# A change to a kernel

A Trainium2 kernel in Tile for eight cores. Each change is traced through the code before it is run; then its result is given, and at the end why.

## The inputs

From the reference program:

~~~python
kernel_name = 'mk_prb_d1_jaxref_r8_bd8a87'
~~~

The reference program's inputs, by name, type and shape, before any split over the cores:

~~~text
L0_attn_x: bfloat16 [8, 512, 128]
L0_attn_W1q: bfloat16 [128, 128]
L0_attn_b1q: bfloat16 [128]
L0_attn_W2q: bfloat16 [128, 128]
L0_attn_b2q: bfloat16 [128]
L0_attn_W1k: bfloat16 [128, 128]
L0_attn_b1k: bfloat16 [128]
L0_attn_W2k: bfloat16 [128, 128]
L0_attn_b2k: bfloat16 [128]
L0_attn_W1v: bfloat16 [128, 128]
L0_attn_b1v: bfloat16 [128]
L0_attn_W2v: bfloat16 [128, 128]
L0_attn_b2v: bfloat16 [128]
L0_attn_ln_w: bfloat16 [128]
L0_attn_ln_b: bfloat16 [128]
L0_ffn_Ws1: bfloat16 [128, 512]
L0_ffn_bs1: bfloat16 [512]
L0_ffn_Ws2: bfloat16 [256, 128]
L0_ffn_bs2: bfloat16 [128]
L0_ffn_We1: bfloat16 [12, 128, 768]
L0_ffn_be1: bfloat16 [12, 768]
L0_ffn_We2: bfloat16 [12, 384, 128]
L0_ffn_be2: bfloat16 [12, 128]
L0_ffn_Wr: bfloat16 [128, 12]
L0_ffn_br: bfloat16 [12]
~~~

## The kernel

This version passes the check below. Parts that the changes do not touch are left out, as marked.

~~~python
import numpy as np
import concourse.bass as bass
import concourse.replica_groups as rg
from concourse import mybir
from concourse.ap import dram_disjoint_views
from concourse.libnrt import PhysicalAddress
BF = mybir.dt.bfloat16
F32 = mybir.dt.float32
AF = mybir.ActivationFunctionType
OP = mybir.AluOpType
ET = mybir.EngineType
E = 12
C = 128
TAU = 1.5
SCALE = float(1.0 / np.sqrt(np.float32(128 * 256)))
WIN = ((0, 48), (0, 96), (32, 128), (80, 128))
REACH = ((0, 1), (1, 2, 0), (2, 1, 3), (3, 2))
X = 32
def input_shard_spec():
    return {"L0_attn_x": (("core_a", "core_b", "hbm"), None, None)}
def _rank_phys(arm, r):
    return rg.logical_to_physical_core_id(arm.logical - arm.logical % 8 + r, arm.node_id_4)
def kernel(tc, ins, outs):
    nc = tc.nc
    out = outs[0]
    A = {k[len("L0_attn_"):]: v for k, v in ins.items() if k.startswith("L0_attn_")}
    Fn = {k[len("L0_ffn_"):]: v for k, v in ins.items() if k.startswith("L0_ffn_")}
    v, s, g, t_, sy = nc.vector, nc.scalar, nc.gpsimd, nc.tensor, nc.sync
    with (
        tc.sbuf_pool(name="const", bufs=1) as cp,
        tc.sbuf_pool(name="work", bufs=1) as wp,
        tc.sbuf_pool(name="rot", bufs=3) as rp,
        tc.psum_pool(name="ps", bufs=1) as pp,
    ):
        banks = [k % 6 for k in range(12)] + [1, 3, 0, 4, 5, 1, 0, 2, 3, 1, 2, 3, 0, 5, 1, 2, 3, 4, 5, 1, 2, 3, 1, 0, 5, 3, 4, 1, 2, 0, 5, 4, 3, 0, 2, 1, 3, 2, 5, 3, 4, 5, 2, 1, 0, 3, 2, 5, 3, 1]
        taken = []
        def pt(name, shape=(128, 512), dt=F32):
            k = len(taken)
            taken.append(name)
            return pp.tile(list(shape), dt, name=name, tag="bank%d" % (banks[k] if k < len(banks) else k % 6), bufs=1)
        ordered = tc.manual_schedule(engines={ET.PE, ET.Activation, ET.DVE, ET.Pool, ET.SP})
        ordered.__enter__()
        x = cp.tile([128, 4, 128], BF, name="x")
        sy.dma_start(out=x[:].rearrange("p (u j) d -> p u j d", j=2), in_=A["x"][0].rearrange("(u p j) d -> p u j d", p=128, j=2))
        be1 = cp.tile([128, 768], BF, name="be1")
        rows = cp.tile([128, 128], BF, name="rows")
        onesb = cp.tile([128, 128], BF, name="onesb")
        mhalf = cp.tile([128, 4], F32, name="mhalf")
        nones = cp.tile([128, 128], BF, name="nones")
        P1 = wp.tile([128, 6, 128, 2], BF, name="P1")
        P2 = wp.tile([128, 6, 128, 2], BF, name="P2")
        P03 = wp.tile([128, 6, 128, 2], BF, name="P03")
        P = (P03, P1, P2, P03)
# ... lines 54 to 59 left out
        Px = wp.tile([128, 2, 128], BF, name="Px")
        ax = wp.tile([128, 3, 128], BF, name="ax")
        offs = cp.tile([128, 5, E], BF, name="offs")
        thr = cp.tile([128, 9], F32, name="thr")
        BD = cp.tile([128, 4, 128], BF, name="BD")
        wcat = cp.tile([128, 4, 32], BF, name="wcat")
# ... lines 66 to 68 left out
        warm = cp.tile([128, 4], F32, name="warm")
        s.activation(out=warm[:], in_=mhalf[:], func=AF.Gelu)
        s.activation(out=be1[:].rearrange("p (a b) -> p a b", b=128), in_=zero.to_broadcast([128, 6, 128]), func=AF.Copy, scale=0.0)
        R = {n: k for k, n in enumerate(("b1v", "b1q", "b1k", "b2q", "b2k", "b2v", "bs1"))}
        def load_row(eng, n, src):
            k = src[:].shape[0] // 128
            r = R[n]
            eng.dma_start(out=rows[r:r + k, :], in_=src[:].rearrange("(r p) -> r p", p=128))
        Wr = cp.tile([128, E], BF, name="Wr")
        br = cp.tile([128, E], BF, name="br")
        W = {n: cp.tile([128, 128], BF, name=n) for n in ("W1q", "W1k", "W1v", "W2q", "W2k", "W2v")}
# ... lines 80 to 90 left out
        Ws1 = cp.tile([128, 2, 2, 128], BF, name="Ws1")
        sy.dma_start(out=Ws1[:], in_=Fn["Ws1"][:, :].rearrange("d (k j p) -> d k j p", k=2, j=2))
        W1 = cp.tile([128, E, 2, 128, 3], BF, name="W1")
        W2 = cp.tile([128, E, 3, 128], BF, name="W2")
        Ws2 = cp.tile([128, 2, 128], BF, name="Ws2")
        lnw = cp.tile([128, 128], BF, name="lnw")
        def load_w1(a, b):
            sy.dma_start(out=W1[:, a:b], in_=Fn["We1"][a:b].rearrange("e d (k p j) -> d e k p j", k=2, j=3))
        def load_w2(a, b):
            sy.dma_start(out=W2[:, a:b], in_=Fn["We2"][a:b].rearrange("e (p j) d -> p e j d", j=3))
# ... lines 101 to 111 left out
        W1x = cp.tile([128, 2, 128, 3], BF, name="W1x")
        W2x = cp.tile([128, 3, 128], BF, name="W2x")
        idx = wp.tile([128, 8], mybir.dt.uint32, name="idx")
        ident = cp.tile([128, 128], BF, name="ident")
        g.affine_select(out=ident[:], in_=onesb[:], pattern=[[-1, 128]], compare_op=OP.is_equal, fill=0.0, base=0, channel_multiplier=1)
        mle = cp.tile([128, 128], BF, name="mle")
# ... lines 118 to 120 left out
        own = cp.tile([128, 128], BF, name="own")
        v.scalar_tensor_tensor(out=own[:], in0=ident[:], scalar=129.0, in1=mle[:], op0=OP.mult, op1=OP.subtract)
        cen = cp.tile([128, 128], BF, name="cen")
        v.scalar_tensor_tensor(out=cen[:], in0=onesb[:], scalar=-1.0 / 128, in1=ident[:], op0=OP.mult, op1=OP.add)
        dummy = pt("dummy")
        def spin(n):
            for _ in range(n):
                t_.matmul(dummy[:], lhsT=onesb[:], rhs=nones[:].unsqueeze(1).to_broadcast([128, 4, 128]), start=True, stop=True)
        spin(4)
        smp = pt("smp")
        t_.matmul(smp[:, 0:E], lhsT=cen[:], rhs=Wr[:], start=True, stop=True)
        whl = wp.tile([128, 2, E], BF, name="whl")
        s.copy(out=whl[:, 0, :], in_=smp[:, 0:E])
        xTp = pt("xTp", shape=(128, 4, 128), dt=BF)
        for t in range(4):
            t_.transpose(xTp[:, t, :], x[:, t, :], ident[:])
        xT = wp.tile([128, 512], BF, name="xT")
# ... lines 138 to 144 left out
        acc = [pp.tile([128, 2, 128], F32, name="acc%d" % u, tag="acc", bufs=2) for u in range(2)]
        for u in range(2):
            t_.matmul(acc[u][:], lhsT=ident[:], rhs=x[:, 2 * u:2 * u + 2, :], start=True, stop=False)
        spin(1)
        st1 = wp.tile([128, 4, 6], F32, name="st1")
        mv1 = wp.tile([128, 4, 2], F32, name="mv1")
        ve1 = wp.tile([128, 4], F32, name="ve1")
        rstd1 = wp.tile([128, 4], F32, name="rstd1")
        bve = wp.tile([128, 4, E], F32, name="bve")
        def stats_of(u):
            for t in (2 * u, 2 * u + 1):
                v.bn_stats(out=st1[:, t, :], in_=x[:, t, :])
            for t in (2 * u, 2 * u + 1):
                v.bn_aggr(out=mv1[:, t, :], in_=st1[:, t, :])
            hs = slice(2 * u, 2 * u + 2)
            v.tensor_scalar(out=ve1[:, hs], in0=mv1[:, hs, 1], scalar1=1e-5, scalar2=None, op0=OP.add)
            g.tensor_tensor(out=rstd1[:, hs], in0=ve1[:, hs], in1=mhalf[:, hs], op=OP.pow)
        def bve_of(u):
            hs = slice(2 * u, 2 * u + 2)
            v.tensor_tensor(out=bve[:, hs], in0=ve1[:, hs].unsqueeze(2).to_broadcast([128, 2, E]), in1=br[:].unsqueeze(1).to_broadcast([128, 2, E]), op=OP.mult)
# ... lines 165 to 172 left out
        iotaT = cp.tile([128, 512], BF, name="iotaT")
        g.iota(iotaT[:], pattern=[[1, 512]], base=-256, channel_multiplier=0, allow_small_or_imprecise_dtypes=True)
        cat = cp.tile([128, 4, E, 2], BF, name="cat")
        g.iota(cat[:, :, :, 0:1], pattern=[[128, 4], [0, E], [0, 1]], base=-256, channel_multiplier=1, allow_small_or_imprecise_dtypes=True)
        pcol = cp.tile([128, 1], F32, name="pcol")
        g.iota(pcol[:], pattern=[[0, 1]], base=0, channel_multiplier=1, allow_small_or_imprecise_dtypes=True)
        g.tensor_scalar(out=offs[:, 4, :], in0=iotaT[:, 256:256 + E], scalar1=1.0 / 2048, scalar2=None, op0=OP.mult)
        lgp = [pt("lgp%d" % u, shape=(128, 2, E)) for u in range(2)]
# ... lines 181 to 184 left out
        cmpv = cp.tile([128, 2, 128, 2], BF, name="cmpv")
        nmr1 = wp.tile([128, 4], F32, name="nmr1")
        brs = wp.tile([128, 4, E], F32, name="brs")
        z = wp.tile([128, 4, E], F32, name="z")
        m8 = wp.tile([128, 4, 8], F32, name="m8")
        top = wp.tile([128, 4, 2, E], BF, name="top")
        rk = wp.tile([128, 4, E], BF, name="rk")
        dn = wp.tile([128, 2, E], F32, name="dn")
        xn = wp.tile([128, 4, 128], BF, name="xn")
        xnT = wp.tile([128, 512], BF, name="xnT")
        xnTp = [pt("xnTp%d" % u, shape=(128, 2, 128), dt=BF) for u in range(2)]
        M = top[:, :, 1, :]
        def brs_of(u):
            hs = slice(2 * u, 2 * u + 2)
            v.tensor_tensor(out=brs[:, hs], in0=bve[:, hs], in1=rstd1[:, hs].unsqueeze(2).to_broadcast([128, 2, E]), op=OP.mult)
        def nmr_of(u):
            hs = slice(2 * u, 2 * u + 2)
            v.scalar_tensor_tensor(out=nmr1[:, hs], in0=mv1[:, hs, 0], scalar=-1.0, in1=rstd1[:, hs], op0=OP.mult, op1=OP.mult)
        def z_of(u):
            hs = slice(2 * u, 2 * u + 2)
            v.tensor_tensor(out=z[:, hs], in0=lgp[u][:], in1=brs[:, hs], op=OP.add)
        def max_of(u):
            for t in (2 * u, 2 * u + 1):
                v.max(out=m8[:, t, :], in_=z[:, t, :])
        def top_of(u):
            hs = slice(2 * u, 2 * u + 2)
            v.tensor_tensor(out=top[:, hs], in0=z[:, hs].unsqueeze(2).to_broadcast([128, 2, 2, E]), in1=m8[:, hs, 0:2].unsqueeze(3).to_broadcast([128, 2, 2, E]), op=OP.is_ge)
        def xn_of(t):
            s.activation(out=xn[:, t, :], in_=x[:, t, :], func=AF.Identity, bias=nmr1[:, t:t + 1], scale=rstd1[:, t:t + 1])
        def xn_transpose(t):
            t_.transpose(xnTp[t // 2][:, t % 2, :], xn[:, t, :], ident[:])
        def xnT_evac(u):
            s.copy(out=xnT[:, 256 * u:256 * u + 256], in_=xnTp[u][:].rearrange("p t c -> p (t c)"))
        def build_p(t):
            a, b = WIN[t]
            v.tensor_tensor(
                out=P[t][:, :, a:b, :],
                in0=rk[:, t, :].rearrange("p (g e) -> p g e", e=2).unsqueeze(2).to_broadcast([128, 6, b - a, 2]),
                in1=cmpv[:, t // 2, a:b, :].unsqueeze(1).to_broadcast([128, 6, b - a, 2]),
                op=OP.is_equal,
            )
# ... lines 226 to 240 left out
        xn_transpose(0)
        t_.matmul(cda[:], lhsT=own[:], rhs=M[:, 0:2], start=True, stop=False)
        t_.matmul(cda[:, 1], lhsT=nones[:], rhs=M[:, 0], start=False, stop=True)
        xn_transpose(1)
        spin(1)
# ... lines 246 to 250 left out
        cdb = pt("cdb", shape=(128, 2, E))
        t_.matmul(cdb[:], lhsT=own[:], rhs=M[:, 2:4], start=True, stop=False)
        t_.matmul(cdb[:, 0], lhsT=nones[:], rhs=M[:, 3], start=False, stop=True)
        dnp = pt("dnp", shape=(128, 2, E))
        t_.matmul(dnp[:], lhsT=own[:], rhs=M[:, 2:4], start=True, stop=False)
        t_.matmul(dnp[:, 0], lhsT=nones[:], rhs=M[:, 3], start=False, stop=False)
        for k in range(2):
            t_.matmul(dnp[:], lhsT=nones[:], rhs=M[:, k].unsqueeze(1).to_broadcast([128, 2, E]), start=False, stop=k == 1)
        xn_transpose(3)
        cnt = pt("cnt", shape=(128, 5, E))
        t_.matmul(cnt[:], lhsT=onesb[:], rhs=offs[:], start=True, stop=False)
        t_.matmul(cnt[:, 0:2], lhsT=onesb[:], rhs=M[:, 0].unsqueeze(1).to_broadcast([128, 2, E]), start=False, stop=False)
        t_.matmul(cnt[:, 2:4], lhsT=onesb[:], rhs=M[:, 3].unsqueeze(1).to_broadcast([128, 2, E]), start=False, stop=False)
# ... lines 264 to 273 left out
        dz = wp.tile([128, 4], F32, name="dz")
        g.tensor_tensor(out=dz[:], in0=m8[:, :, 0], in1=m8[:, :, 1], op=OP.subtract)
        dr = wp.tile([128, 4], F32, name="dr")
        g.tensor_tensor(out=dr[:], in0=dz[:], in1=rstd1[:], op=OP.mult)
        msk = cp.tile([128, 2, 2, 128], BF, name="msk")
        g.tensor_copy(out=msk[:, 0], in_=mle[:].unsqueeze(1).to_broadcast([128, 2, 128]))
        g.tensor_tensor(out=msk[:, 1, 0, :], in0=mle[:], in1=ident[:], op=OP.subtract)
        th = wp.tile([128, 4], F32, name="th")
        s.activation(out=th[:], in_=dr[:], func=AF.Tanh, scale=0.5 / TAU)
        cnts = wp.tile([128, 5, E], F32, name="cnts")
        s.copy(out=cnts[:], in_=cnt[:])
        btp = pt("btp", shape=(128, 16), dt=BF)
        t_.transpose(btp[:], rows[0:16, :], ident[0:16, 0:16])
        bcol = wp.tile([128, 16], F32, name="bcol")
        s.copy(out=bcol[:], in_=btp[:])
        becol = wp.tile([128, 6, E], F32, name="becol")
        w2 = wp.tile([128, 4], F32, name="w2")
        g.tensor_scalar(out=w2[:], in0=th[:], scalar1=-0.5, scalar2=0.5, op0=OP.mult, op1=OP.add)
        e1t = wp.tile([128, 4, E], F32, name="e1t")
        g.tensor_tensor(out=e1t[:], in0=top[:, :, 0, :], in1=th[:].unsqueeze(2).to_broadcast([128, 4, E]), op=OP.mult)
        mw = wp.tile([128, 4, E], F32, name="mw")
# ... lines 295 to 298 left out
        b2vb = wp.tile([128, 1], BF, name="b2vb")
        g.tensor_copy(out=b2vb[:], in_=bcol[:, R["b2v"]:R["b2v"] + 1])
        bqs = wp.tile([128, 1], F32, name="bqs")
        g.tensor_scalar(out=bqs[:], in0=bcol[:, R["b2q"]:R["b2q"] + 1], scalar1=SCALE, scalar2=None, op0=OP.mult)
        g.tensor_copy(out=msk[:, 1, 1, :], in_=mle[:])
        def bc(n, k=0):
            return bcol[:, R[n] + k:R[n] + k + 1]
        hps, hT = {}, {}
        bep = {}
        def be_columns():
            bep[0] = pt("bep", shape=(128, 6, E))
            b1 = be1[:].rearrange("e (k p j) -> e k p j", k=2, j=3)
            for k in range(2):
                for j in range(3):
                    t_.matmul(bep[0][:, 3 * k + j, :], lhsT=b1[:, k, :, j], rhs=ident[:, 0:E], start=True, stop=True)
        def be_evac():
            s.copy(out=becol[:], in_=bep[0][:])
        def hid(n):
            hps[n] = pt("h" + n)
            hid_half(n, 0)
        def hid_half(n, u):
            t_.matmul(hps[n][:, 256 * u:256 * u + 256], lhsT=W["W1" + n][:], rhs=xnT[:, 256 * u:256 * u + 256], start=True, stop=True)
        def hid_gelu(n):
            hT[n] = wp.tile([128, 512], BF, name="hT" + n)
            s.activation(out=hT[n][:], in_=hps[n][:], func=AF.Gelu, bias=bc("b1" + n))
        xg = wp.tile([128, E, C], BF, name="xg")
        xgp = {}
        def gather(ch, ts):
            if ch not in xgp:
                xgp[ch] = pt("xgp%d" % ch, shape=(128, 6, 32, 2))
            need = REACH[ch]
            for t in ts:
                a, b = max(WIN[t][0], 32 * ch), min(WIN[t][1], 32 * ch + 32)
                o = xgp[ch][:, :, a - 32 * ch:b - 32 * ch, :]
                t_.matmul(o, lhsT=xn[:, t, :], rhs=P[t][:, :, a:b, :], start=t == need[0], stop=t == need[-1])
        def copy(eng, o, i):
            (eng.copy if eng is s else eng.tensor_copy)(out=o, in_=i)
        def gather_evac(ch, eng):
            copy(eng, xg[:, :, 32 * ch:32 * ch + 32].rearrange("p (g e) c -> p g c e", e=2), xgp[ch][:])
        wTb = {}
        wT = wp.tile([128, 128], BF, name="wT")
        def w_transpose():
            wTb[0] = pt("wTp", shape=(128, 128), dt=BF)
            t_.transpose(wTb[0][:], wcat[:].rearrange("p t e -> p (t e)"), ident[:])
        def w_evac(eng):
            copy(eng, wT[:], wTb[0][:])
        def acc_bias():
            for u in range(2):
                t_.matmul(acc[u][:], lhsT=wT[:], rhs=BD[:, 2 * u:2 * u + 2, :], start=False, stop=False)
        qT = wp.tile([128, 512], BF, name="qT")
        kT = wp.tile([128, 512], BF, name="kT")
        vv = wp.tile([128, 4, 128], BF, name="vv")
        qkv = {}
        cenb = {}
        W2vT = wp.tile([128, 128], BF, name="W2vT")
        W2vc = wp.tile([128, 128], BF, name="W2vc")
        def wv_transpose():
            cenb[0] = pt("wvT", shape=(128, 128), dt=BF)
            t_.transpose(cenb[0][:], W["W2v"][:], ident[:])
        def wv_tevac(eng):
            copy(eng, W2vT[:], cenb[0][:])
        def wv_center():
            cenb[1] = pt("wvc", shape=(128, 128))
            t_.matmul(cenb[1][:], lhsT=W2vT[:], rhs=cen[:], start=True, stop=True)
        def wv_evac(eng):
            copy(eng, W2vc[:], cenb[1][:])
        def v_mm():
            vps = qkv["v"] = pt("vps")
            t_.matmul(vps[:], lhsT=b2vb[:].to_broadcast([128, 128]), rhs=cen[:].unsqueeze(1).to_broadcast([128, 4, 128]), start=True, stop=False)
            for t in range(4):
                t_.matmul(vps[:, t * 128:(t + 1) * 128], lhsT=hT["v"][:, t * 128:(t + 1) * 128], rhs=W2vc[:], start=False, stop=t == 3)
        def v_evac(eng):
            copy(eng, vv[:].rearrange("p t d -> p (t d)"), qkv["v"][:])
        def qk_mm(n):
            qkv[n] = pt(n + "ps")
            t_.matmul(qkv[n][:], lhsT=W["W2" + n][:], rhs=hT[n][:], start=True, stop=True)
        def q_evac(eng):
            if eng is s:
                s.activation(out=qT[:], in_=qkv["q"][:], func=AF.Identity, bias=bqs[:], scale=SCALE)
            else:
                v.tensor_scalar(out=qT[:], in0=qkv["q"][:], scalar1=SCALE, scalar2=bqs[:], op0=OP.mult, op1=OP.add)
        def k_evac(eng):
            if eng is s:
                s.activation(out=kT[:], in_=qkv["k"][:], func=AF.Identity, bias=bc("b2k"))
            else:
                v.tensor_scalar(out=kT[:], in0=qkv["k"][:], scalar1=bc("b2k"), scalar2=None, op0=OP.add)
        tkb = {}
        def slots(es):
            if not tkb:
                tkb[0] = pt("tkp", shape=(128, E, 2, 2))
            for e in es:
                o = tkb[0][:, e]
                for t in (1, 2):
                    t_.matmul(o, lhsT=P[t][:, e // 2, :, e % 2], rhs=cat[:, t, e, :].unsqueeze(1).to_broadcast([128, 2, 2]), start=t == 1, stop=False)
                t_.matmul(o, lhsT=P03[:, e // 2, :, e % 2], rhs=cat[:, 0::3, e, :], start=False, stop=True)
        def slots_evac(h, eng):
            ps = slice(64 * h, 64 * h + 64)
            copy(eng, tk[ps], tkb[0][ps, :, h, :])
        tk = wp.tile([128, E, 2], F32, name="tk")
        hg, ha, gg, ac, y, PT = {}, {}, {}, {}, {}, {}
        def Hg(e):
            hg[e] = pt("hg", shape=(128, 3, C))
            for j in range(3):
                t_.matmul(hg[e][:, j, :], lhsT=W1[:, e, 1, :, j], rhs=xg[:, e, :], start=True, stop=True)
        def Ha(e):
            ha[e] = pt("ha", shape=(128, 4, C))
            for j in range(3):
                t_.matmul(ha[e][:, j, :], lhsT=W1[:, e, 0, :, j], rhs=xg[:, e, :], start=True, stop=True)
        def G(e, j):
            if e not in gg:
                gg[e] = rp.tile([128, 3, C], BF, name="gg", bufs=4)
            s.activation(out=gg[e][:, j, :], in_=hg[e][:, j, :], func=AF.Gelu, bias=becol[:, 3 + j, e:e + 1])
        def Mu(e, j):
            if e not in ac:
                ac[e] = rp.tile([128, 3, C], BF, name="ac", bufs=4)
            v.scalar_tensor_tensor(out=ac[e][:, j, :], in0=ha[e][:, j, :], scalar=becol[:, j, e:e + 1], in1=gg[e][:, j, :], op0=OP.add, op1=OP.mult)
        def Y(e):
            yp = ha[e][:, 3, :]
            for j in range(3):
                t_.matmul(yp, lhsT=ac[e][:, j, :], rhs=W2[:, e, j, :], start=j == 0, stop=j == 2)
        def weigh(eng, o, i, w):
            if eng is s:
                s.activation(out=o, in_=i, func=AF.Copy, scale=w)
            else:
                v.tensor_scalar(out=o, in0=i, scalar1=w, scalar2=None, op0=OP.mult)
        def Ye(e, eng):
            y[e] = wp.tile([128, 128], BF, name="y%d" % e)
            weigh(eng, y[e][:], ha[e][:, 3, :], tk[:, e, 1:2])
        def T(e, eng):
            PT[e] = wp.tile([128, 512], BF, name="PT%d" % e)
            eng.tensor_scalar(out=PT[e][:], in0=iotaT[:], scalar1=tk[:, e, 0:1], scalar2=None, op0=OP.is_equal)
        def Co(e, u, stop):
            for j in range(2):
                t = 2 * u + j
                t_.matmul(acc[u][:, j, :], lhsT=PT[e][:, t * 128:(t + 1) * 128], rhs=y[e][:], start=False, stop=stop and j == 1)
        ST, scp = {}, {}
        def score(j):
            n = 512 - 256 * (j // 2)
            scp[j] = pt("sc%d" % j)
            t_.matmul(scp[j][:, 0:n], lhsT=kT[:, j * 128:(j + 1) * 128], rhs=qT[:, 512 - n:], start=True, stop=True)
        def score_mask(j):
            ST[j] = wp.tile([128, 512 - 256 * (j // 2)], BF, name="ST%d" % j)
            v.tensor_tensor(out=ST[j][:, 0:256], in0=scp[j][:, 0:256], in1=msk[:, j % 2].rearrange("p a b -> p (a b)"), op=OP.mult)
        def score_rest(j, eng):
            copy(eng, ST[j][:, 256:512], scp[j][:, 256:512])
        sq2 = wp.tile([128, 128], BF, name="sq2")
        ss2 = wp.tile([128, 4], F32, name="ss2")
        ve2 = wp.tile([128, 4], F32, name="ve2")
        ow = wp.tile([128, 4, 128], BF, name="ow")
        on = wp.tile([128, 4, 128], BF, name="on")
        rstd2 = wp.tile([128, 4], F32, name="rstd2")
        ops = {}
        def attend():
            ops[0] = pt("ops")
            for i in range(4):
                js = range(2) if i < 2 else range(4)
                for j in js:
                    o = (i - 2 * (j // 2)) * 128
                    t_.matmul(ops[0][:, i * 128:(i + 1) * 128], lhsT=ST[j][:, o:o + 128], rhs=vv[:, j, :], start=j == 0, stop=j == js[-1])
        def ln2_square(t, eng):
            i = ops[0][:, t * 128:(t + 1) * 128]
            s.activation(out=sq2[:], in_=i, func=AF.Square, accum_out=ss2[:, t:t + 1])
        def ln2_rstd():
            g.tensor_scalar(out=ve2[:], in0=ss2[:], scalar1=1.0 / 128, scalar2=1e-5, op0=OP.mult, op1=OP.add)
            g.tensor_tensor(out=rstd2[:], in0=ve2[:], in1=mhalf[:], op=OP.pow)
        def ln2_norm(t, eng):
            weigh(eng, on[:, t, :], ops[0][:, t * 128:(t + 1) * 128], rstd2[:, t:t + 1])
        def ln2_weigh(u):
            hs = slice(2 * u, 2 * u + 2)
            g.tensor_tensor(out=ow[:, hs], in0=on[:, hs], in1=lnw[:].unsqueeze(1).to_broadcast([128, 2, 128]), op=OP.mult)
        def ln2_add(u):
            t_.matmul(acc[u][:], lhsT=ident[:], rhs=ow[:, 2 * u:2 * u + 2], start=False, stop=False)
        xp = {}
        mm = wp.tile([128, 16], F32, name="mm")
        over = wp.tile([128, 9], F32, name="over")
        flag = wp.tile([128, 1], F32, name="flag")
        idxf = wp.tile([128, 1], F32, name="idxf")
        oh = wp.tile([128, E], BF, name="oh")
        eqx = wp.tile([128, 1], BF, name="eqx")
        moh = wp.tile([128, 2, E], BF, name="moh")
        zz = wp.tile([128, 2, 3, E], F32, name="zz")
        rw = wp.tile([128, 2, 3], BF, name="rw")
        xgx = wp.tile([128, X], BF, name="xgx")
        tkx = wp.tile([128, 2], F32, name="tkx")
        gx = wp.tile([128, 3, X], BF, name="gx")
        yx = wp.tile([128, 128], BF, name="yx")
        PTx = wp.tile([128, 512], BF, name="PTx")
        def fullest(k):
            if k == 0:
                v.max(out=mm[:, 0:8], in_=cnts[:, 4])
            if k == 1:
                v.max_index(out=idx[:], in_max=mm[:, 0:8], in_values=cnts[:, 4])
            if k == 2:
                v.max(out=mm[:, 8:16], in_=cnts[:, 0:4].rearrange("p a e -> p (a e)"))
            if k == 3:
                v.scalar_tensor_tensor(out=over[:], in0=mm[:, 0:9], scalar=1.0, in1=thr[:], op0=OP.mult, op1=OP.is_gt, accum_out=flag[:])
        def x_load():
            reg = nc.values_load(idx[0:1, 0:1], engines=[ET.SP], min_val=0, max_val=E - 1)
            sy.dma_start(out=W1x[:], in_=Fn["We1"][bass.ds(reg, 1)].rearrange("e d (k p j) -> d (e k) p j", k=2, j=3))
            sy.dma_start(out=W2x[:], in_=Fn["We2"][bass.ds(reg, 1)].rearrange("e (p j) d -> p (e j) d", j=3))
        def x_pick():
            g.tensor_copy(out=idxf[:], in_=idx[:, 0:1])
            g.tensor_scalar(out=oh[:], in0=iotaT[:, 256:256 + E], scalar1=idxf[:], scalar2=None, op0=OP.is_equal)
            g.tensor_tensor(out=moh[:], in0=M[:, 2:4], in1=oh[:].unsqueeze(1).to_broadcast([128, 2, E]), op=OP.mult)
            g.tensor_scalar(out=eqx[:], in0=pcol[:], scalar1=idxf[:], scalar2=None, op0=OP.is_equal)
            for t in range(2):
                g.tensor_tensor(out=zz[:, t, 0:2], in0=cat[:, 2 + t].rearrange("p e k -> p k e"), in1=oh[:].unsqueeze(1).to_broadcast([128, 2, E]), op=OP.mult)
        def x_place(k):
            if k == 0:
                v.scalar_tensor_tensor(out=zz[:, :, 2], in0=dn[:], scalar=1.0, in1=moh[:], op0=OP.subtract, op1=OP.mult)
            if k == 1:
                with nc.allow_low_precision("one term of each sum is not 0"):
                    v.tensor_reduce(out=rw[:], in_=zz[:], axis=mybir.AxisListType.X, op=OP.add)
            if k == 2:
                v.tensor_tensor(out=Px[:, :, 0:X], in0=iotaT[:, 256 - X:256].unsqueeze(1).to_broadcast([128, 2, X]), in1=rw[:, :, 2].unsqueeze(2).to_broadcast([128, 2, X]), op=OP.is_equal)
        def x_gather():
            b = xp["g"] = pt("xpg", shape=(128, X + 2))
            for t in range(2):
                t_.matmul(b[:, 0:X], lhsT=xn[:, 2 + t, :], rhs=Px[:, t, 0:X], start=t == 0, stop=t == 1)
            for t in range(2):
                t_.matmul(b[:, X:X + 2], lhsT=Px[:, t, :], rhs=rw[:, t, 0:2], start=t == 0, stop=t == 1)
        def x_evac(eng):
            copy(eng, xgx[:], xp["g"][:, 0:X])
            copy(eng, tkx[:], xp["g"][:, X:X + 2])
        def x_hid():
            b = xp["h"] = pt("xph", shape=(128, 6 * X + 128))
            for k in (1, 0):
                for j in range(3):
                    o = b[:, (3 * k + j) * X:(3 * k + j + 1) * X]
                    t_.matmul(o, lhsT=be1[:].rearrange("e (k p j) -> e k p j", k=2, j=3)[:, k, :, j], rhs=eqx[:].to_broadcast([128, X]), start=True, stop=False)
                    t_.matmul(o, lhsT=W1x[:, k, :, j], rhs=xgx[:], start=False, stop=True)
        def x_gelu():
            s.activation(out=gx[:].rearrange("p j c -> p (j c)"), in_=xp["h"][:, 3 * X:6 * X], func=AF.Gelu)
        def x_mul():
            v.tensor_tensor(out=ax[:, :, 0:X], in0=xp["h"][:, 0:3 * X].rearrange("p (j c) -> p j c", j=3), in1=gx[:], op=OP.mult)
        def x_out():
            o = xp["h"][:, 6 * X:]
            for j in range(3):
                t_.matmul(o, lhsT=ax[:, j, :], rhs=W2x[:, j, :], start=j == 0, stop=j == 2)
        def x_yevac(eng):
            weigh(eng, yx[:], xp["h"][:, 6 * X:], tkx[:, 1:2])
        def x_T(eng):
            eng.tensor_scalar(out=PTx[:], in0=iotaT[:], scalar1=tkx[:, 0:1], scalar2=None, op0=OP.is_equal)
        def x_co(u, stop):
            for j in range(2):
                t = 2 * u + j
                t_.matmul(acc[u][:, j, :], lhsT=PTx[:, t * 128:(t + 1) * 128], rhs=yx[:], start=False, stop=stop and j == 1)
        def spill(tail):
            fl = nc.values_load(flag[0:1, 0:1].bitcast(mybir.dt.int32), engines=[ET.PE, ET.Activation, ET.DVE], min_val=0, max_val=2 ** 31 - 1, skip_runtime_bounds_check_because="only compared with 0")
            with tc.If(fl > 0, preferred_fallthrough_block=False) as cmp:
                rest = wp.tile([128, 4, E], F32, name="rest")
                inx = wp.tile([128, 2, 2], F32, name="inx")
                for t, (a, b) in enumerate(WIN):
                    v.tensor_scalar(out=rest[:, t], in0=rk[:, t], scalar1=float(129 - b if t < 2 else a + 1), scalar2=None, op0=OP.is_lt)
                v.tensor_tensor(out=rest[:], in0=rest[:], in1=M, op=OP.mult)
                v.tensor_scalar(out=inx[:, 0], in0=rw[:, :, 2], scalar1=-0.5, scalar2=None, op0=OP.is_lt)
                v.tensor_scalar(out=inx[:, 1], in0=rw[:, :, 2], scalar1=-0.5 - X, scalar2=None, op0=OP.is_gt)
                v.tensor_tensor(out=inx[:, 0], in0=inx[:, 0], in1=inx[:, 1], op=OP.mult)
                ohx = wp.tile([128, 2, E], F32, name="ohx")
                v.tensor_tensor(out=ohx[:], in0=oh[:].unsqueeze(1).to_broadcast([128, 2, E]), in1=inx[:, 0].unsqueeze(2).to_broadcast([128, 2, E]), op=OP.mult)
                v.tensor_tensor(out=rest[:, 2:4], in0=rest[:, 2:4], in1=ohx[:], op=OP.subtract)
                v.tensor_tensor(out=rest[:], in0=rest[:], in1=cat[:, :, :, 1], op=OP.mult)
                fg = wp.tile([128, 512], BF, name="fg")
                fa = wp.tile([128, 3, 512], BF, name="fa")
                fy = wp.tile([128, 4, 128], BF, name="fy")
                for e in range(E):
                    for j in range(3):
                        pg, pa = pt("fpg"), pt("fpa")
                        t_.matmul(pg[:], lhsT=W1[:, e, 1, :, j], rhs=xnT[:], start=True, stop=True)
                        t_.matmul(pa[:], lhsT=W1[:, e, 0, :, j], rhs=xnT[:], start=True, stop=True)
                        s.activation(out=fg[:], in_=pg[:], func=AF.Gelu, bias=becol[:, 3 + j, e:e + 1])
                        v.scalar_tensor_tensor(out=fa[:, j], in0=pa[:], scalar=becol[:, j, e:e + 1], in1=fg[:], op0=OP.add, op1=OP.mult)
                    py = pt("fpy", shape=(128, 4, 128))
                    for t in range(4):
                        for j in range(3):
                            t_.matmul(py[:, t], lhsT=fa[:, j, t * 128:(t + 1) * 128], rhs=W2[:, e, j, :], start=j == 0, stop=j == 2)
                    v.tensor_tensor(out=fy[:], in0=py[:], in1=rest[:, :, e].unsqueeze(2).to_broadcast([128, 4, 128]), op=OP.mult)
                    for u in range(2):
                        t_.matmul(acc[u][:], lhsT=ident[:], rhs=fy[:, 2 * u:2 * u + 2], start=False, stop=False)
                tail()
            with cmp.Else():
                tail()
        shp, sa, sg = {}, {}, {}
        def sh(j, k):
            shp[j, k] = pt("sh%d%d" % (j, k))
            t_.matmul(shp[j, k][:], lhsT=Ws1[:, k, j, :], rhs=xnT[:], start=True, stop=True)
        def sh_gelu(j):
            sg[j] = wp.tile([128, 512], BF, name="sg%d" % j)
            s.activation(out=sg[j][:], in_=shp[j, 1][:], func=AF.Gelu, bias=bc("bs1", 2 + j))
        def sh_mul(j):
            sa[j] = wp.tile([128, 512], BF, name="sa%d" % j)
            v.scalar_tensor_tensor(out=sa[j][:], in0=shp[j, 0][:], scalar=bc("bs1", j), in1=sg[j][:], op0=OP.add, op1=OP.mult)
        def sh_add(j, u):
            for t in (2 * u, 2 * u + 1):
                t_.matmul(acc[u][:, t - 2 * u, :], lhsT=sa[j][:, t * 128:(t + 1) * 128], rhs=Ws2[:, j, :], start=False, stop=False)
        res = [wp.tile([128, 2, 128], BF, name="res%d" % u) for u in range(2)]
        wv_transpose()
        hid("q")
        hid("k")
        hid_half("k", 1)
        wv_tevac(s)
        hid_half("q", 1)
        hid("v")
        hid_gelu("k")
        gather(0, (0, 1))
        sh(0, 1)
        hid_gelu("q")
        hid_half("v", 1)
        gather(2, (2,))
        qk_mm("k")
        sh_gelu(0)
        fullest(0)
        gather(2, (1,))
        fullest(2)
        fullest(1)
        x_load()
        qk_mm("q")
        k_evac(v)
        gather_evac(0, s)
        x_pick()
        gather(2, (3,))
        slots(range(2))
        slots(range(2, E))
        q_evac(s)
        fullest(3)
        gather_evac(2, v)
        hid_gelu("v")
        wv_center()
        score(0)
        slots_evac(0, v)
        wv_evac(v)
        sh(1, 0)
        slots_evac(1, s)
        score_mask(0)
        sh(1, 1)
        T(0, g)
        v_mm()
        T(1, v)
        score_rest(0, s)
        T(10, v)
        sh_gelu(1)
        x_place(0)
        score(2)
        T(4, v)
        gather(3, (3,))
        gather(3, (2,))
        x_place(1)
        v_evac(s)
        score_mask(2)
        score(1)
        gather(1, (1,))
        x_place(2)
        T(7, g)
        gather_evac(3, s)
        sh_mul(1)
        gather(1, (2,))
        x_gather()
        gather(1, (0,))
        sh(0, 0)
        x_evac(s)
        score_mask(1)
        w_transpose()
        gather_evac(1, s)
        sh_add(1, 1)
        sh_add(1, 0)
        sh_mul(0)
        be_columns()
        w_evac(s)
        score(3)
        score_rest(1, s)
        Hg(1)
        T(6, g)
        Ha(1)
        be_evac()
        score_mask(3)
        G(1, 0)
        Hg(5)
        Ha(5)
        T(9, v)
        G(1, 1)
        Hg(3)
        Mu(1, 0)
        G(1, 2)
        Hg(4)
        Mu(1, 1)
        G(5, 0)
        sh_add(0, 0)
        sh_add(0, 1)
        G(5, 1)
        Mu(1, 2)
        Ha(4)
        T(5, g)
        G(5, 2)
        Mu(5, 0)
        Y(1)
        G(3, 0)
        Mu(5, 1)
        Ha(3)
        G(4, 0)
        Mu(5, 2)
        G(4, 1)
        Ye(1, v)
        Y(5)
        G(4, 2)
        Mu(4, 0)
        Hg(8)
        G(3, 1)
        Mu(3, 0)
        Co(1, 0, False)
        T(2, g)
        G(3, 2)
        Ha(8)
        Ye(5, v)
        Co(1, 1, False)
        G(8, 0)
        Mu(3, 1)
        Hg(0)
        G(8, 1)
        Mu(4, 1)
        Co(5, 0, False)
        G(8, 2)
        Ha(0)
        Mu(4, 2)
        Co(5, 1, False)
        G(0, 0)
        Mu(3, 2)
        Hg(6)
        G(0, 1)
        Y(4)
        Mu(8, 2)
        x_T(g)
        G(0, 2)
        Y(3)
        Mu(8, 1)
        G(6, 0)
        acc_bias()
        Ye(4, v)
        G(6, 1)
        Hg(11)
        Ye(3, v)
        G(6, 2)
        Co(4, 0, False)
        Mu(0, 1)
        Co(4, 1, False)
        G(11, 0)
        Hg(10)
        Mu(0, 2)
        G(11, 1)
        Ha(10)
        Mu(0, 0)
        attend()
        T(8, g)
        G(10, 0)
        Mu(8, 0)
        G(10, 1)
        Mu(10, 0)
        G(10, 2)
        Mu(10, 1)
        G(11, 2)
        Y(0)
        Ha(11)
        Mu(10, 2)
        ln2_square(2, s)
        Y(8)
        Ye(0, v)
        ln2_square(1, s)
        Hg(7)
        Mu(11, 2)
        T(3, g)
        Y(10)
        Ye(8, s)
        Ha(7)
        Mu(11, 1)
        ln2_square(0, s)
        Co(0, 0, False)
        Ye(10, v)
        Co(8, 0, False)
        G(7, 0)
        Ha(6)
        Mu(11, 0)
        G(7, 1)
        Co(0, 1, False)
        Co(10, 1, False)
        Mu(7, 0)
        ln2_square(3, s)
        Co(10, 0, False)
        Y(11)
        Mu(6, 2)
        G(7, 2)
        Hg(2)
        ln2_rstd()
        Mu(7, 1)
        Co(8, 1, False)
        Ye(11, s)
        Ha(2)
        Mu(7, 2)
        G(2, 0)
        Co(3, 0, False)
        Mu(6, 1)
        x_hid()
        G(2, 1)
        Mu(6, 0)
        G(2, 2)
        Y(7)
        Mu(2, 0)
        Co(3, 1, False)
        x_gelu()
        Y(6)
        T(11, g)
        Mu(2, 1)
        Ye(7, s)
        Hg(9)
        x_mul()
        Ye(6, s)
        Mu(2, 2)
        Ha(9)
        G(9, 0)
        Co(7, 1, False)
        ln2_norm(0, v)
        Co(6, 1, False)
        G(9, 1)
        Co(7, 0, False)
        Mu(9, 0)
        G(9, 2)
        x_out()
        Mu(9, 1)
        Y(2)
        ln2_norm(1, s)
        Co(6, 0, False)
        Mu(9, 2)
        ln2_norm(2, s)
        Co(11, 0, False)
        ln2_weigh(0)
        Co(11, 1, False)
        x_yevac(v)
        ln2_norm(3, s)
        Y(9)
        Ye(2, v)
        x_co(1, False)
        ln2_weigh(1)
        x_co(0, False)
        Ye(9, v)
        Co(2, 0, False)
        Co(2, 1, False)
        ln2_add(1)
        def tail():
            Co(9, 0, True)
            v.tensor_tensor(out=res[0][:], in0=acc[0][:], in1=ow[:, 0:2], op=OP.add)
            Co(9, 1, True)
            s.copy(out=res[1][:], in_=acc[1][:])
        spill(tail)
        ordered.__exit__(None, None, None)
        every = [wp.tile([128, 8, 2, 128], BF, name="every%d" % u) for u in range(2)]
        views = dram_disjoint_views(out[:, :, :], 6)
        ov = [w.rearrange("r (u p j) d -> p r u j d", p=128, j=2) for w in views]
        with tc.collective(replica_groups=[list(range(8))], shared_outs=[w[:] for w in every], sems=4) as cc:
            for arm in tc.SwitchCoreId([ET.Pool, ET.SP]):
                me = arm.logical % 8
                if me:
                    dst = _rank_phys(arm, 0)
                    pa = PhysicalAddress.from_phys(dst, node_id=arm.pa.node_id)
                    mask = rg.get_dma_mask_from_physical(arm.pa.phys, dst)
                    for u in range(2):
                        for h in range(2):
                            ps = slice(64 * h, 64 * h + 64)
# ... lines 864 to 875 left out
~~~

## The check

Each version is built for the chip and then run in the instruction-level simulator with its race detector on. The run must end, and the outputs must be finite and agree with the reference within bounds. A version can fail by a data race, a semaphore race, a deadlock, NaN or inf, wrong values, a read of memory that it has not written, or a refusal by the build. The simulator fills memory that was never written with NaN and refuses most reads of bytes that still belong to an earlier tile. Tile gives a tile its slot at its first write; tiles of one tag take their slots in the order in which the code first writes them, while other ready work may be reordered; a deadlock over slots is found when the kernel is built. The race detector takes semaphore waits and drains, with what follows from them, as order. Queue order serves between TensorE's matmuls and transposes, except in the row-tile case below; on another engine it does not order a compute instruction's write after an earlier compute instruction's read, whatever the distance. It also counts as data races, when nothing orders them, two engines on one PSUM bank and 32-partition quadrant, reads included; two matmuls from different row tiles of one tiling mode into one bank and quadrant; and two Pool instructions in which different Q7 cores both read or both write the same 16 partitions, the cores being counted from each operand's start partition. A wait on an engine's compute instruction covers its earlier compute instructions. Most reads of SBUF or PSUM bytes last written under another tensor's name are refused, padding included.

## Change 1, to the kernel above

~~~diff
--- before.py
+++ after.py
@@ -32,7 +32,7 @@
         tc.sbuf_pool(name="rot", bufs=3) as rp,
         tc.psum_pool(name="ps", bufs=1) as pp,
     ):
-        banks = [k % 6 for k in range(12)] + [1, 3, 0, 4, 5, 1, 0, 2, 3, 1, 2, 3, 0, 5, 1, 2, 3, 4, 5, 1, 2, 3, 1, 0, 5, 3, 4, 1, 2, 0, 5, 4, 3, 0, 2, 1, 3, 2, 5, 3, 4, 5, 2, 1, 0, 3, 2, 5, 3, 1]
+        banks = [k % 6 for k in range(12)] + [1, 3, 0, 4, 5, 1, 3, 2, 0, 3, 5, 4, 2, 5, 3, 0, 4, 2, 0, 3, 1, 4, 2, 5, 0, 3, 2, 4, 0, 3, 2, 4, 0, 5, 1, 4, 0, 3, 2, 4, 5, 2, 0, 3, 2, 4, 3, 5, 4, 0]
         taken = []
         def pt(name, shape=(128, 512), dt=F32):
             k = len(taken)
@@ -593,258 +593,258 @@
                 t_.matmul(acc[u][:, t - 2 * u, :], lhsT=sa[j][:, t * 128:(t + 1) * 128], rhs=Ws2[:, j, :], start=False, stop=False)
         res = [wp.tile([128, 2, 128], BF, name="res%d" % u) for u in range(2)]
         wv_transpose()
-        hid("q")
         hid("k")
+        hid("v")
         hid_half("k", 1)
         wv_tevac(s)
-        hid_half("q", 1)
-        hid("v")
+        hid_half("v", 1)
+        hid("q")
         hid_gelu("k")
         gather(0, (0, 1))
-        sh(0, 1)
+        gather(1, (1,))
+        hid_gelu("v")
+        hid_half("q", 1)
+        qk_mm("k")
+        sh(1, 1)
         hid_gelu("q")
-        hid_half("v", 1)
-        gather(2, (2,))
-        qk_mm("k")
-        sh_gelu(0)
         fullest(0)
-        gather(2, (1,))
+        gather(1, (2,))
         fullest(2)
+        k_evac(v)
+        slots(range(2))
+        gather(1, (0,))
+        slots(range(2, E))
+        gather_evac(0, s)
+        sh_gelu(1)
         fullest(1)
         x_load()
+        gather_evac(1, v)
+        x_pick()
+        w_transpose()
+        be_columns()
+        fullest(3)
+        slots_evac(0, s)
+        sh(0, 1)
+        slots_evac(1, s)
+        w_evac(s)
+        gather(3, (3,))
+        be_evac()
+        T(0, v)
+        gather(3, (2,))
+        sh_gelu(0)
+        T(2, v)
+        wv_center()
+        sh(0, 0)
+        T(5, v)
+        gather(2, (2,))
+        gather_evac(3, s)
+        T(4, g)
+        T(6, v)
+        gather(2, (1,))
+        x_place(0)
+        gather(2, (3,))
+        sh_mul(0)
         qk_mm("q")
-        k_evac(v)
-        gather_evac(0, s)
-        x_pick()
-        gather(2, (3,))
-        slots(range(2))
-        slots(range(2, E))
+        gather_evac(2, s)
+        sh(1, 0)
         q_evac(s)
-        fullest(3)
-        gather_evac(2, v)
-        hid_gelu("v")
-        wv_center()
+        x_place(1)
+        Hg(3)
+        sh_mul(1)
+        Hg(2)
+        T(3, g)
+        sh_add(0, 0)
+        G(3, 0)
+        Ha(3)
+        G(3, 1)
+        x_place(2)
         score(0)
-        slots_evac(0, v)
         wv_evac(v)
-        sh(1, 0)
-        slots_evac(1, s)
+        G(3, 2)
+        score(3)
+        Mu(3, 0)
+        sh_add(1, 1)
+        G(2, 0)
+        score(1)
         score_mask(0)
-        sh(1, 1)
-        T(0, g)
+        G(2, 1)
+        Hg(5)
+        score_mask(3)
+        G(2, 2)
+        sh_add(0, 1)
+        sh_add(1, 0)
+        T(10, g)
+        G(5, 0)
+        score_rest(0, v)
+        score(2)
+        G(5, 1)
+        Hg(6)
+        Mu(3, 2)
+        G(5, 2)
         v_mm()
-        T(1, v)
-        score_rest(0, s)
-        T(10, v)
-        sh_gelu(1)
-        x_place(0)
-        score(2)
-        T(4, v)
-        gather(3, (3,))
-        gather(3, (2,))
-        x_place(1)
-        v_evac(s)
         score_mask(2)
-        score(1)
-        gather(1, (1,))
-        x_place(2)
+        G(6, 0)
+        Mu(3, 1)
+        G(6, 1)
+        Hg(1)
+        score_mask(1)
+        Ha(1)
+        G(6, 2)
+        Y(3)
+        G(1, 0)
+        T(9, g)
+        v_evac(v)
+        Ha(2)
+        G(1, 1)
+        G(1, 2)
+        Mu(2, 2)
+        score_rest(1, s)
+        Hg(4)
+        Mu(2, 0)
+        Hg(9)
+        Ye(3, s)
+        Mu(1, 0)
+        Ha(4)
+        G(4, 0)
+        Mu(1, 1)
+        Co(3, 1, False)
+        G(9, 0)
+        T(1, g)
+        attend()
+        Mu(4, 0)
+        G(9, 1)
+        Mu(1, 2)
+        G(4, 1)
+        Mu(2, 1)
+        G(4, 2)
+        Co(3, 0, False)
+        Mu(4, 1)
+        G(9, 2)
+        Y(1)
+        Hg(8)
+        Mu(4, 2)
+        ln2_square(1, s)
+        Y(2)
+        Ye(1, v)
+        ln2_square(0, s)
         T(7, g)
-        gather_evac(3, s)
-        sh_mul(1)
-        gather(1, (2,))
-        x_gather()
-        gather(1, (0,))
-        sh(0, 0)
-        x_evac(s)
-        score_mask(1)
-        w_transpose()
-        gather_evac(1, s)
-        sh_add(1, 1)
-        sh_add(1, 0)
-        sh_mul(0)
-        be_columns()
-        w_evac(s)
-        score(3)
-        score_rest(1, s)
-        Hg(1)
-        T(6, g)
-        Ha(1)
-        be_evac()
-        score_mask(3)
-        G(1, 0)
-        Hg(5)
+        Ha(9)
+        Y(4)
+        Ye(2, v)
+        ln2_square(3, s)
+        Co(1, 0, False)
+        Mu(9, 1)
+        G(8, 0)
+        Ha(8)
+        Mu(9, 2)
+        Co(2, 1, False)
+        G(8, 1)
+        Hg(11)
+        Mu(9, 0)
+        G(8, 2)
+        acc_bias()
+        Ye(4, s)
+        Mu(8, 1)
+        Co(2, 0, False)
+        Ha(11)
+        G(11, 0)
+        Mu(8, 2)
+        T(8, g)
+        Y(9)
+        G(11, 1)
+        Mu(8, 0)
+        Co(4, 1, False)
+        Co(4, 0, False)
+        G(11, 2)
+        Mu(11, 0)
         Ha(5)
-        T(9, v)
-        G(1, 1)
-        Hg(3)
-        Mu(1, 0)
-        G(1, 2)
-        Hg(4)
-        Mu(1, 1)
-        G(5, 0)
-        sh_add(0, 0)
-        sh_add(0, 1)
-        G(5, 1)
-        Mu(1, 2)
-        Ha(4)
-        T(5, g)
-        G(5, 2)
-        Mu(5, 0)
-        Y(1)
-        G(3, 0)
-        Mu(5, 1)
-        Ha(3)
-        G(4, 0)
-        Mu(5, 2)
-        G(4, 1)
-        Ye(1, v)
-        Y(5)
-        G(4, 2)
-        Mu(4, 0)
-        Hg(8)
-        G(3, 1)
-        Mu(3, 0)
-        Co(1, 0, False)
-        T(2, g)
-        G(3, 2)
-        Ha(8)
-        Ye(5, v)
-        Co(1, 1, False)
-        G(8, 0)
-        Mu(3, 1)
-        Hg(0)
-        G(8, 1)
-        Mu(4, 1)
-        Co(5, 0, False)
-        G(8, 2)
-        Ha(0)
-        Mu(4, 2)
-        Co(5, 1, False)
-        G(0, 0)
-        Mu(3, 2)
-        Hg(6)
-        G(0, 1)
-        Y(4)
-        Mu(8, 2)
-        x_T(g)
-        G(0, 2)
-        Y(3)
-        Mu(8, 1)
-        G(6, 0)
-        acc_bias()
-        Ye(4, v)
-        G(6, 1)
-        Hg(11)
-        Ye(3, v)
-        G(6, 2)
-        Co(4, 0, False)
-        Mu(0, 1)
-        Co(4, 1, False)
-        G(11, 0)
-        Hg(10)
-        Mu(0, 2)
-        G(11, 1)
-        Ha(10)
-        Mu(0, 0)
-        attend()
-        T(8, g)
-        G(10, 0)
-        Mu(8, 0)
-        G(10, 1)
-        Mu(10, 0)
-        G(10, 2)
-        Mu(10, 1)
-        G(11, 2)
-        Y(0)
-        Ha(11)
-        Mu(10, 2)
+        Ye(9, s)
+        Mu(11, 1)
+        Y(8)
         ln2_square(2, s)
-        Y(8)
-        Ye(0, v)
-        ln2_square(1, s)
         Hg(7)
         Mu(11, 2)
-        T(3, g)
+        Co(9, 1, False)
+        Ye(8, s)
+        Mu(5, 2)
+        Co(9, 0, False)
+        Ha(7)
+        G(7, 0)
+        ln2_rstd()
+        Mu(5, 0)
+        Y(11)
+        G(7, 1)
+        Mu(5, 1)
+        Co(8, 0, False)
+        Co(8, 1, False)
+        G(7, 2)
+        Mu(7, 0)
+        x_gather()
+        Co(1, 1, False)
+        Ye(11, s)
+        Y(5)
+        Mu(7, 1)
+        x_evac(s)
+        Ha(6)
+        Mu(7, 2)
+        Hg(10)
+        Ye(5, s)
+        T(11, g)
+        Mu(6, 1)
+        Ha(10)
+        G(10, 0)
+        Y(7)
+        Mu(6, 0)
+        Co(5, 0, False)
+        G(10, 1)
+        Mu(6, 2)
+        x_hid()
+        G(10, 2)
+        Mu(10, 0)
+        Co(5, 1, False)
+        Ye(7, s)
+        Y(6)
+        Mu(10, 1)
+        Hg(0)
+        x_gelu()
+        Mu(10, 2)
+        x_T(g)
+        Ha(0)
+        Ye(6, s)
+        ln2_norm(0, v)
+        Co(11, 1, False)
+        G(0, 0)
+        Co(11, 0, False)
+        x_mul()
+        Co(6, 1, False)
+        G(0, 1)
+        Co(6, 0, False)
+        Mu(0, 0)
+        Co(7, 0, False)
+        G(0, 2)
+        x_out()
+        Mu(0, 1)
+        ln2_norm(1, s)
+        Co(7, 1, False)
         Y(10)
-        Ye(8, s)
-        Ha(7)
-        Mu(11, 1)
-        ln2_square(0, s)
-        Co(0, 0, False)
-        Ye(10, v)
-        Co(8, 0, False)
-        G(7, 0)
-        Ha(6)
-        Mu(11, 0)
-        G(7, 1)
-        Co(0, 1, False)
-        Co(10, 1, False)
-        Mu(7, 0)
-        ln2_square(3, s)
-        Co(10, 0, False)
-        Y(11)
-        Mu(6, 2)
-        G(7, 2)
-        Hg(2)
-        ln2_rstd()
-        Mu(7, 1)
-        Co(8, 1, False)
-        Ye(11, s)
-        Ha(2)
-        Mu(7, 2)
-        G(2, 0)
-        Co(3, 0, False)
-        Mu(6, 1)
-        x_hid()
-        G(2, 1)
-        Mu(6, 0)
-        G(2, 2)
-        Y(7)
-        Mu(2, 0)
-        Co(3, 1, False)
-        x_gelu()
-        Y(6)
-        T(11, g)
-        Mu(2, 1)
-        Ye(7, s)
-        Hg(9)
-        x_mul()
-        Ye(6, s)
-        Mu(2, 2)
-        Ha(9)
-        G(9, 0)
-        Co(7, 1, False)
-        ln2_norm(0, v)
-        Co(6, 1, False)
-        G(9, 1)
-        Co(7, 0, False)
-        Mu(9, 0)
-        G(9, 2)
-        x_out()
-        Mu(9, 1)
-        Y(2)
-        ln2_norm(1, s)
-        Co(6, 0, False)
-        Mu(9, 2)
+        Mu(0, 2)
         ln2_norm(2, s)
-        Co(11, 0, False)
-        ln2_weigh(0)
-        Co(11, 1, False)
         x_yevac(v)
         ln2_norm(3, s)
-        Y(9)
-        Ye(2, v)
+        ln2_weigh(0)
+        Y(0)
+        Ye(10, v)
+        x_co(0, False)
         x_co(1, False)
+        Ye(0, v)
         ln2_weigh(1)
-        x_co(0, False)
-        Ye(9, v)
-        Co(2, 0, False)
-        Co(2, 1, False)
+        Co(10, 1, False)
+        Co(10, 0, False)
         ln2_add(1)
         def tail():
-            Co(9, 0, True)
+            Co(0, 0, True)
             v.tensor_tensor(out=res[0][:], in0=acc[0][:], in1=ow[:, 0:2], op=OP.add)
-            Co(9, 1, True)
+            Co(0, 1, True)
             s.copy(out=res[1][:], in_=acc[1][:])
         spill(tail)
         ordered.__exit__(None, None, None)
~~~

### Trace

1. The diff hunk by hunk.
- Hunk 1: the last 50 entries of `banks`, so the PSUM tag (bank0 to bank5) of the next 50 `pt` calls after the first 12.
- Hunk 2: the call order from `hid("k")` to `ln2_add(1)`. It reorders matmuls, evacuations, `G`, `Mu`, `Y`, `Ye`, `Co` and `T`, moves some between ScalarE, VectorE and Pool, and touches SBUF tags `gg` and `ac` (`bufs=4` each), the PSUM bank tags and `acc`.
- `tail()`: the last expert becomes 0 instead of 9. No shape, pool size or other function body changes.

2. Does the list length still match? `pt` calls after the first 12: 3 `hid`, 4 `xgp`, 3 `qkv`, 4 `sh`, 4 `score`, 12 `Hg`, 12 `Ha`, and wvT, wvc, tkp, bep, wTp, ops, xpg, xph. That makes 50, and the new list has 50. The first 12 are dummy, smp, xTp, two lgp, two xnTp, cda, cdb, dnp, cnt and btp; cda's creation is in an omitted line, but the sum of 12 fits.

3. Does any tile take a bank whose holder is still to be read in a later line? First trips:
- wvT 1, hk 3, hv 0, hq 4, xgp0 5.
- xgp1 1, after `wv_tevac(s)`. kps 3, after `hid_gelu("k")`. sh11 2. tkp 0, after `hid_gelu("v")`.
- wTp 3, after `k_evac(v)`. bep 5, after `gather_evac(0, s)`. sh01 4, after `hid_gelu("q")`. xgp3 2, after `sh_gelu(1)`.
- wvc 5, after `be_evac()`. sh00 3, after `w_evac(s)`. xgp2 0, after `slots_evac(1, s)`. qps 4, after `sh_gelu(0)`. sh10 2, after `gather_evac(3, s)`.

sh11's predecessor cdb has its reader in omitted lines, before this hunk. No collision so far.

4. Middle trips:
- Hg3 0, Hg2 3, Ha3 1, score0 4, score3 2 (after `sh_mul(1)`), score1 5 (after `wv_evac(v)`).
- Hg5 0 (after `G(3, 2)`), score2 3 (after `G(2, 2)`), Hg6 2 (after `score_mask(3)`), vps 4 (after `score_rest(0, v)`).
- Hg1 0, Ha1 3 (after `score_mask(2)`), Ha2 2 (after `G(6, 2)`), Hg4 4 (after `v_evac(v)`), Hg9 0, Ha4 5 (after `score_rest(1, s)`), ops 1 (after `Ye(3, s)`).

Last trips:
- Hg8 4, Ha9 0, Ha8 3, Hg11 2, Ha11 4, Ha5 5, Hg7 2, Ha7 0.
- xpg 3, Ha6 2, Hg10 4, Ha10 3 (after `x_evac(s)`), xph 5 (after `Ye(5, s)`), Hg0 4 (after `G(10, 2)`), Ha0 0 (after `Ye(7, s)`).

Every bank's last reader stands before its next holder, so PSUM slots close.

5. Accumulation flags. `REACH[1] = (1, 2, 0)` meets calls in the order 1, 2, 0. `REACH[2] = (2, 1, 3)` meets 2, 1, 3. `REACH[3] = (3, 2)` meets 3, 2. The start matmul is first in each. The first covers all 32 columns: 32..64 for t=1, 64..96 for t=2, 96..128 for t=3. The Trainium skill's page on PSUM says that `first_mm` clears the bits of the whole bank over the quadrants written; each group has its bank to itself, so this holds.

6. Producers before consumers. All four `gather_evac` calls precede `Hg(3)`. `be_evac()` precedes `G(3, 0)`. Both `slots_evac` calls precede `T(0, v)`. All score masks, both rests and `v_evac(v)` precede `attend()`. `x_place(2)` precedes `x_gather()`, and `x_evac(s)` precedes `x_T(g)`. All twelve `T` calls are present, each before its `Co`. `Co` appears once per expert and half, with 0 in the tail. `fullest(3)` follows 0 and 2. No missing write here.

7. Engine legality of moved calls. `slots_evac(0, s)`, `score_rest(0, v)`, `v_evac(v)` and `gather_evac(1, v)` read PSUM on ScalarE or VectorE, both allowed. Pool's `T` calls read only SBUF. These close.

8. Rotating tag `ac`: `ac[e] = rp.tile([128, 3, C], BF, name="ac", bufs=4)`, first written by an expert's first `Mu` and last read by `Y(e)`. At `Mu(4, 0)` the live ones are 2, 1 and 4, since `Y(3)` is past. At `Mu(5, 2)` they are 11 and 5, since `Y(8)` is past. Never more than four; this one closes.

9. Rotating tag `gg`: `gg[e] = rp.tile([128, 3, C], BF, name="gg", bufs=4)`, first written by the expert's first `G` on ScalarE, last read by its third `Mu` on VectorE. First-write order is 3, 2, 5, 6, 1, 4, 9, 8 and so on. Do four slots suffice?
- `G(3, 0)`, `G(2, 0)`, `G(5, 0)`, `G(6, 0)` take four slots. gg[3]'s readers are `Mu(3, 0)`, `Mu(3, 2)`, `Mu(3, 1)`; the last stands just before `G(6, 1)`.
- `G(1, 0)` is the fifth. gg[3] is finished by earlier lines, so its slot is reused. Live: 2, 5, 6, 1.
- `G(4, 0)` is the sixth. Printed before it after `G(1, 0)` are `Mu(2, 2)`, `Mu(2, 0)` and `Mu(1, 0)` only. gg[2] still owes `Mu(2, 1)`, gg[1] owes `Mu(1, 1)` and `Mu(1, 2)`, and gg[5] and gg[6] owe all three, after `Ha(5)` and `Ha(6)` far below.

So four tiles are live and a fifth is asked for.

10. Can the wait resolve because VectorE catches up? The lines run:
`G(4, 0)`, `Mu(1, 1)`, `Co(3, 1, False)`, `G(9, 0)`, `T(1, g)`, `attend()`, `Mu(4, 0)`, `G(9, 1)`, `Mu(1, 2)`, `G(4, 1)`, `Mu(2, 1)`.
VectorE can run `Mu(1, 1)`. Next on it is `Mu(4, 0)`, which reads `gg[4][:, 0, :]`, written by `G(4, 0)`. `G(4, 0)` needs a slot, and the nearest releases are `Mu(1, 2)` and `Mu(2, 1)`, both behind `Mu(4, 0)` on VectorE. The cycle is `G(4, 0)` → `Mu(1, 2)` → `Mu(4, 0)` → `G(4, 0)`. The Trainium skill's PSUM page gives ScalarE and VectorE queues as strict FIFO, so neither engine overtakes.

11. Could the scheduler move `Mu(2, 1)` or `Mu(1, 2)` forward? `tc.manual_schedule(engines={ET.PE, ET.Activation, ET.DVE, ET.Pool, ET.SP})` is entered before these lines and left only after `spill(tail)`. Its name and set indicate that code order is kept on these engines.

12. Does the same count condemn the code before the change? There, at `G(11, 0)`, the live tiles are 8, 0, 6 and 11, exactly four. At `G(10, 0)`, `Mu(0, 0)` has already stood, leaving 8, 6, 11 and 10, again four. The old order fills the four slots without exceeding them, so the count method agrees with a passing kernel. The new order hoists experts 5 and 6 early and keeps both live until late, so `G(9, 0)` would even make six.

13. Weighing: banks, flags, producers and `ac` close. The `gg` tag needs a fifth slot at `G(4, 0)`, and the release lies behind a consumer of that same write. This is met while slots are assigned, before any run, and depends only on code order. The forecast is a deadlock found at build. The remaining doubt is whether the manual schedule really pins VectorE order.

Verdict before the run: it deadlocks (chance of passing: 6 in 100).

### Result

The version deadlocked.

~~~text
concourse.bass_interp.DeadlockException: Deadlock detected!
Tile gg_651 (needed by I-652, InstActivation from kernel.py::410) is waiting for a slot of tag 'gg' (without tag= or offset=, a tile's tag is its name) of pool 'rot' (bufs=4); all of that tag's slots are held by gg_562, gg_582, gg_602, gg_620.
If the tiles on a line above must be live at the same time, raise bufs= for their tag or give some of them another tag.
Core 0, ins I-657, InstActivation from kernel.py::410 deadlocked waiting for instruction I-652, InstActivation from kernel.py::410 to start in instruction I-657
Core 0, ins I-674, InstTensorScalarPtr from kernel.py::414 deadlocked waiting for instruction I-652, InstActivation from kernel.py::410 to complete in instruction I-674
Core 0, ins I-675, InstActivation from kernel.py::410 deadlocked waiting for instruction I-652, InstActivation from kernel.py::410 to start in instruction I-675
Core 0, ins I-676, InstTensorScalarPtr from kernel.py::414 deadlocked waiting for instruction I-674, InstTensorScalarPtr from kernel.py::414 to start in instruction I-676
Core 0, ins I-678, InstTensorScalarPtr from kernel.py::414 deadlocked waiting for instruction I-676, InstTensorScalarPtr from kernel.py::414 to start in instruction I-678
Core 0, ins I-679, InstActivation from kernel.py::410 deadlocked waiting 
~~~

## Trying a fix

Steps 9 and 10 found this: gg_651 is the tile of `G(4, 0)`, and gg_562, gg_582, gg_602 and gg_620 are those of experts 2, 5, 6 and 1. Step 12 counts six tiles at `G(9, 0)`, so a repair has to supply six slots.

~~~diff
--- before.py
+++ after.py
@@ -407,5 +407,5 @@
         def G(e, j):
             if e not in gg:
-                gg[e] = rp.tile([128, 3, C], BF, name="gg", bufs=4)
+                gg[e] = rp.tile([128, 3, C], BF, name="gg", bufs=6)
             s.activation(out=gg[e][:, j, :], in_=hg[e][:, j, :], func=AF.Gelu, bias=becol[:, 3 + j, e:e + 1])
         def Mu(e, j):
~~~

Experts 2, 5, 6, 1, 4 and 9 are the most that `gg` holds; `G(8, 0)` and `G(11, 0)` find four live, counting their own. Two more slots cost 1536 bytes per partition, which the printed tiles leave free. The `ac` count stays at three, and each PSUM bank is read out before its next holder. The remaining risk is a fault in the new order that the deadlock hid, resting on lines left out. Chance of passing: 90 in 100.

The patched version passed the check.

The run confirms that six `gg` slots end the deadlock and that no further fault shows in the check; it was not run on a chip. The patch cures the fault and keeps the whole new order, for 1536 more bytes per partition. "has to supply six slots" is too strong: with five, `G(9, 0)` would wait for `Mu(1, 2)`, which stands behind nothing that needs `G(9, 0)`. That was not run. The claim of free space passed over left-out lines.

## Why change 1 failed

The deciding rule is that a first write may wait for a slot only if the release does not need that same write, whether through a consumer of it or through its own queue. The `bufs=4` in the `rp.tile` call for `gg` sets the count, and the message's chain of waits shows that queue order is kept under `tc.manual_schedule`. The old order was protected because it kept at most four tiles live, as at `G(11, 0)`: 8, 0, 6, 11.

On a chip. The build stops while the instructions are being ordered, so no program exists and nothing reaches a chip.

The trace in hindsight. Steps 9 and 10 decided it, and both hold. Step 12's counts of four before the change, at `G(11, 0)` and `G(10, 0)`, and of six at `G(9, 0)` in the new order also come out the same when recounted.

Step 2's total of 50 leaves out the 84 `pt` calls inside `spill`, which fall past the list and take `k % 6`; the verdict does not rest on it.

Step 2 rested on the left-out creation of cda. Step 3 rested on left-out lines for the readers of cda, dnp and xnTp1 as well as of cdb, since those tiles hold the banks that wvT, hk and hv take. Step 11 inferred from a name that the schedule is pinned; the result settles that doubt, because the later `Mu` calls on VectorE wait for the earlier ones to start. The patched version keeps the same bank list and call order and changes only the slot count, which bears out steps 3 to 8 as far as the check reaches.

To carry over. When a change reorders calls under a pinned schedule, list for each rotating tag the first writes and last reads in the new order, and check that no first write needs a slot whose release itself needs that write, through a consumer of it or through its own queue.
